# A change to a kernel

A Trainium2 kernel in raw Bass. Each change is traced through the code before it is run; then its result is given, and at the end why.

## The inputs

From the reference program:

~~~python
kernel_name = 'mk_prb_d1_jaxref_r4_a3a1dd'
~~~

The reference program's inputs, by name, type and shape:

~~~text
L0_attn_x: float32 [2, 2048, 256]
L0_attn_Wqk_t: float32 [256, 256]
L0_attn_Wv_t: float32 [256, 256]
L0_attn_Wo_t: float32 [256, 256]
L0_attn_tau_t: float32 [16, 1, 1]
L0_attn_Wqk_c: float32 [256, 256]
L0_attn_Wv_c: float32 [256, 256]
L0_attn_Wo_c: float32 [256, 256]
L0_attn_tau_c: float32 [8, 1, 1]
L0_attn_ln1_w: float32 [256]
L0_attn_ln1_b: float32 [256]
L0_attn_ln2_w: float32 [256]
L0_attn_ln2_b: float32 [256]
L0_attn_gamma1: float32 [256]
L0_attn_gamma2: float32 [256]
L0_ffn_router_W: float32 [256, 8]
L0_ffn_router_b: float32 [8]
L0_ffn_W1: float32 [8, 256, 1024]
L0_ffn_b1: float32 [8, 1024]
L0_ffn_W2: float32 [8, 1024, 256]
L0_ffn_b2: float32 [8, 256]
~~~

## The kernel

This version passes the check below. Parts that the changes do not touch are left out, as marked.

~~~python
from contextlib import ExitStack
import numpy as np
import concourse.bass as bass
from concourse import mybir
F32 = mybir.dt.float32
F32R = mybir.dt.float32r
I32 = mybir.dt.int32
U32 = mybir.dt.uint32
ALU = mybir.AluOpType
ACT = mybir.ActivationFunctionType
AX = mybir.AxisListType
P = 128
EPS = 1e-5
def at_least(eng, sem, value):
    if isinstance(value, int) and value <= 0:
        return
    eng.wait_ge(sem, value)
def apart(eng):
    eng.nop(nofuse=True)
def build(nc, x, Wqk_t, Wv_t, Wo_t, tau_t, Wqk_c, Wv_c, Wo_c, tau_c, ln1_w, ln1_b, ln2_w, ln2_b,
          gamma1, gamma2, router_W, router_b, W1, b1, W2, b2, out):
    NB, S, D = x.shape
    H = tau_t.shape[0]
    CH = tau_c.shape[0]
    DH = D // H
    CD = D // CH
    NE, _, F = W1.shape
    KC = D // P
    FC = F // P
    TOK = NB * S
    TILES = TOK // P
    TB = S // P
    GT = 4
    GROUPS = TILES // GT
    GN = GT * P
    GB = GROUPS // NB
    HC = P // DH
    SLOT_TILES = (TOK - NE) // P + NE
    VW = DH + 1
    NCHUNK = S // 512
    QK_SCALE = 1.0 / float(np.sqrt(DH))
    CQ_SCALE = 1.0 / float(np.sqrt(S))
    xt = x.rearrange("b (t p) d -> p (b t) d", p=P)
    outt = out.rearrange("b (t p) d -> p (b t) d", p=P)
    q_parts = nc.dram_tensor("q_parts", [2, NB * D, S], F32).ap()
    w_parts = nc.dram_tensor("w_parts", [2, NB * H, S], F32).ap()
    x_slots = nc.dram_tensor("x_slots", [SLOT_TILES * P, D], F32).ap()
    y_slots = nc.dram_tensor("y_slots", [SLOT_TILES * P, D], F32).ap()
    xn_rows = nc.dram_tensor("xn_rows", [P, TILES, D], F32).ap()
    b1_cols = nc.dram_tensor("b1_cols", [NE, P, FC], F32).ap()
    with ExitStack() as ctx:
        def sb(name, shape, dt=F32):
            return ctx.enter_context(nc.sbuf_tensor(name, shape, dt))
        def sem(name):
            return ctx.enter_context(nc.semaphore(name))
        ps = ctx.enter_context(nc.psum_tensor("ps", [P, 8, 512], F32))
# ... lines 57 to 68 stand in the diff
        wqkc = sb("wqkc", [P, KC, D])
        woc = sb("woc", [P, KC, D])
        wvcT = sb("wvcT", [P, KC, D])
        l1w = sb("l1w", [P, KC])
        l1b = sb("l1b", [P, KC])
        l2w = sb("l2w", [P, D])
        l2b = sb("l2b", [P, D])
        g1r = sb("g1r", [P, D])
        g2r = sb("g2r", [P, D])
        tau_e = sb("tau_e", [P, NB * H])
        tauc = sb("tauc", [P, KC])
        ones = sb("ones", [P, P])
        blockones = sb("blockones", [P, P])
        diag = sb("diag", [P, CD])
        gate = sb("gate", [P, TILES])
        pos_u = sb("pos_u", [P, TILES], U32)
        emap = sb("emap", [1, SLOT_TILES], I32)
        nhalf = sb("nhalf", [P, GT])
        mv1 = sb("mv1", [P, 2, GT, 2])
        mv2 = sb("mv2", [P, 2, GT, 2])
        st1 = sb("st1", [P, 2, GT, 6])
        ve1 = sb("ve1", [P, 2, GT])
        ve2 = sb("ve2", [P, 2, GT])
        rs1 = sb("rs1", [P, 2, GT])
        rs2 = sb("rs2", [P, 2, GT])
        xg = sb("xg", [P, 2, GT, D])
        mid = ctx.enter_context(ExitStack())
        stat = mid.enter_context(nc.sbuf_tensor("stat", [P, 2, S], F32R))
        mov = mid.enter_context(nc.sbuf_tensor("mov", [P, 2, S // 2], F32R))
        work = mid.enter_context(nc.sbuf_tensor("work", [P, 9952], F32))
        def views(area):
            at = [0]
            def take(shape, dt=F32):
                n = int(np.prod(shape))
                words = n if dt == F32 else n // 2
                v = area[:, at[0]:at[0] + words]
                at[0] += words
                assert at[0] <= area.shape[1], at[0]
                if dt != F32:
                    v = v.bitcast(dt)
                if len(shape) > 1:
                    names = "abcdef"[:len(shape)]
                    v = v.rearrange("p (" + " ".join(names) + ") -> p " + " ".join(names),
# ... lines 112 to 118 stand in the diff
        aT = take([2, KC, GN])
        qp = views(XN_REST)([2, 2, KC, GN])
        take = views(early[:, :])
        wqk = take([KC, D])
        wv = take([KC, D])
        wvc = take([KC, D])
        take = views(early[:, :])
        xs = take([3, D])
        b2s = take([3, D])
        take = views(work[:, :])
        Vh = take([2, TB, VW])
        lent = take([2 * 2 * GN])
        wp = views(lent)([2, 2, GN])
        take_b = views(lent)
        osb = take_b([2, 512])
        hT = take_b([FC, P])
# ... lines 135 to 141 stand in the diff
        qr = take_b([KC, GN])
        wf = take_b([GN])
        wr = take_b([GN])
        spare = take([3 * GN])
        take_b = views(spare)
        lg = take_b([TILES, NE])
        ex = take_b([TILES, NE])
        mask = take_b([TILES, NE])
        cnt = take_b([TILES, NE])
        cum = take_b([TILES, NE])
# ... lines 152 to 156 left out
        s32 = take([4, TILES])
# ... lines 158 to 166 left out
        b1T = take([NE * FC])
# ... lines 168 to 187 left out
        xn_kept = [sem("xn_kept0"), sem("xn_kept1")]
# ... lines 189 to 196 left out
        v_taken = sem("v_taken")
# ... lines 198 to 215 left out
        v_copied = sem("v_copied")
        tau_bits = tau_e[:, :].bitcast(I32)
        HALF = P // 2
        AUX = 3 * DH
# ... lines 220 to 224 left out
        def fill_stack(sp, i, hh):
            r0 = i * 2 * DH + hh * DH
            w = w_parts[:, bass.ds(i * 2 + hh, 1), :].rearrange("c h n -> (c h) n")
            for r in range(2):
                at = r * HALF
                for k, part in enumerate((0, 0, 1)):
                    sp.dma_start(stat_raw[at + k * DH:at + (k + 1) * DH, hh], q_parts[part, bass.ds(r0, DH), :]
                                 ).then_inc(stack_loaded[hh], 16)
                for k, part in enumerate((0, 1, 0)):
                    sp.dma_start(mov_raw[at + k * DH:at + (k + 1) * DH, hh].rearrange("d (k n) -> d k n", k=2),
                                 q_parts[part, bass.ds(r0, DH), :].rearrange("d (k r n) -> d r k n", r=2, k=2)[:, r]
                                 ).then_inc(stack_loaded[hh], 16)
                sp.dma_start(stat_raw[at + AUX + 2:at + AUX + 4, hh], w).then_inc(stack_loaded[hh], 16)
# ... lines 238 to 245 stand in the diff
            @block.sync
            def _(sp):
                def load_x(G, par):
                    at_least(sp, xn_ready, G - 1)
                    sp.dma_start(xg[:, par], xt[:, bass.ds(G * GT, GT), :]).then_inc(xload[par], 16)
                def keep(G, par):
                    sp.wait_ge(xn_ready, G + 1)
                    sp.dma_start(XN[:, bass.ds(G * GT, GT), :], xng[:, par]).then_inc(xn_kept[par], 16)
                    sp.dma_start(xn_rows[:, bass.ds(G * GT, GT), :], xng[:, par]).then_inc(xn_kept[par], 16)
                def store_q(G, par):
                    b, tok = G // GB, (G % GB) * GN
                    sp.wait_ge(q_split, G + 1)
                    for part in range(2):
                        sp.dma_start(q_parts[part, bass.ds(b * D, D), bass.ds(tok, GN)]
                                     .rearrange("(c p) n -> p c n", p=P), qp[:, par, part]).then_inc(q_stored[par], 16)
                def store_w(G, par):
                    b, tok = G // GB, (G % GB) * GN
                    sp.wait_ge(w_split, G + 1)
                    for c in range(KC):
                        sp.dma_start(w_parts[:, bass.ds(b * H + c * HC, HC), bass.ds(tok, GN)].rearrange("c h n -> h c n"),
# ... lines 266 to 277 left out
                for b in range(NB):
                    const(tau_e[:, b * H:(b + 1) * H], tau_t.rearrange("h a b -> (h a b)").partition_broadcast(P))
# ... lines 280 to 285 left out
                sp.dma_start(b1row[0:NE * FC], b1.rearrange("e (c p) -> (e c) p", p=P)).then_inc(turned_loaded, 16)
# ... lines 287 to 311 left out
            def _(pool):
                nc.gpsimd.memset(nhalf[:, :], -0.5)
                nc.gpsimd.memset(zero, 0.0).then_inc(zero_made, 1)
                nc.gpsimd.memset(ident[:, :], 0.0)
                nc.gpsimd.memset(ones[:, :], 1.0)
                nc.gpsimd.memset(tri, 1.0)
# ... lines 318 to 324 stand in the diff
                                        base=0, pattern=[[-1, P]], channel_multiplier=1)
                nc.gpsimd.affine_select(out=tri, in_=tri, compare_op=ALU.is_gt, fill=0.0,
                                        base=0, pattern=[[1, P]], channel_multiplier=-1)
                nc.gpsimd.affine_select(out=sel[:, 0:HC], in_=sel[:, 0:HC], compare_op=ALU.is_ge, fill=0.0,
                                        base=0, pattern=[[-DH, HC]], channel_multiplier=1)
# ... lines 330 to 334 left out
                nc.gpsimd.affine_select(out=sel[:, 0:HC], in_=sel[:, 0:HC], compare_op=ALU.is_ge, fill=0.0,
                                        base=DH - 1, pattern=[[DH, HC]], channel_multiplier=-1)
# ... lines 337 to 350 left out
                def back(G, par):
# ... lines 352 to 357 left out
                    at_least(pool, w_stored[par], 2 * 16 * (G // 2))
# ... lines 359 to 366 left out
                def group(G, par, last=False):
# ... lines 368 to 370 left out
                    if not isinstance(G, int) or G >= 2:
# ... lines 372 to 385 left out
                pool.wait_ge(v_taken, 2 * GB)
# ... lines 387 to 392 left out
            def _(dve):
                def stats_x(G, par):
# ... lines 395 to 407 left out
                    nc.vector.tensor_scalar(ve1[:, par], mv1[:, par, :, 1], EPS, None, ALU.add).then_inc(var1_ready, 1)
                def make_xn(G, par):
# ... lines 410 to 429 left out
                    nc.vector.tensor_scalar(ve2[:, par], mv2[:, par, :, 1], EPS, None, ALU.add).then_inc(var2_ready, 1)
# ... lines 431 to 463 left out
                nc.vector.tensor_tensor(lg, ps[:, 2, 0:TILES * NE].rearrange("p (t e) -> p t e", e=NE),
                                        rb.unsqueeze(1).broadcast_to([P, TILES, NE]), ALU.add).then_inc(lg_ready, 1)
# ... lines 466 to 478 left out
            def _(act):
                def take_turned(G, par, k):
                    act.wait_ge(tr_ready, 4 * G + k + 1)
                    if k == 0:
                        at_least(act, router_done, G - 1)
                    if k == 2:
                        at_least(act, v_ready, 2 * (G - 1))
                    if k < 2:
                        nc.scalar.copy(xnT[:, par, k], ps[:, k]).then_inc(tr_taken, 1)
# ... lines 488 to 490 left out
                def take_q(G, par):
                    for M in range(KC):
                        act.wait_ge(q_ready, 2 * G + M + 1)
                        if M == 0:
                            at_least(act, q_split, G)
                            at_least(act, w_ready, G)
                        nc.scalar.activation(sq[:, M], ps[:, 3 + M], ACT.Square)
                        nc.scalar.copy(qf[:, M], ps[:, 3 + M]).then_inc(q_taken, 1)
# ... lines 499 to 507 stand in the diff
                    nc.scalar.copy(wf[0:64], ps[0:64, 7]).then_inc(w_taken, 1)
                def group(G, par, last=False):
                    take_q(G, par)
                    if not last:
# ... lines 512 to 531 left out
                nc.scalar.copy(b1T, ps[:, 0, 0:NE * FC]).then_inc(b1_copied, 1)
                nc.scalar.copy(wvcT[:, :, :], ps[:, 1].rearrange("p (a b) -> p a b", a=KC))
            @block.tensor
            def _(pe):
                def turn(G, par, k):
# ... lines 537 to 541 left out
                    at_least(pe, tr_taken, 4 * G + k - 1)
                    for t in range(GT):
                        last = nc.tensor.transpose(ps[:, k % 2, t * P:(t + 1) * P],
                                                   src[:, par, t, (k % 2) * P:(k % 2 + 1) * P], ident[:, :])
                    last.then_inc(tr_ready, 1)
                def router(G, par):
                    pe.wait_ge(tr_taken, 4 * G + 2)
                    for t in range(GT):
                        for c in range(KC):
                            last = nc.tensor.matmul(ps[:, 2, bass.ds((G * GT + t) * NE, NE)],
# ... lines 552 to 554 left out
                def product_q(G, par):
                    pe.wait_ge(tr_taken, 4 * G + 4)
                    for M in range(KC):
                        at_least(pe, q_taken, 2 * (G - 1) + M + 1)
# ... lines 559 to 570 left out
                def product_w(G):
                    pe.wait_ge(q_taken, 2 * G + 2)
                    at_least(pe, w_taken, G)
# ... lines 574 to 603 left out
                nc.tensor.transpose(ps[:, 0, 0:NE * FC], b1row[0:NE * FC], ident[0:NE * FC, 0:NE * FC])
                for d in range(KC):
                    for k in range(KC):
                        last = nc.tensor.transpose(ps[:, 1, (d * KC + k) * P:(d * KC + k + 1) * P],
                                                   wvc[:, k, d * P:(d + 1) * P], ident[:, :])
                last.then_inc(b1_turned, 1)
        take_w = views(XNW[:, :])
        w1s = take_w([3, KC, F])
        w2s = take_w([3, FC, D])
        b1s = take([3, FC])
        take_s = views(spare)
        xsT = take_s([3, KC, P])
        ysb = take_s([3, D])
        PAIRS = NB * H // 2
# ... lines 618 to 624 stand in the diff
        logits_ready = sem("logits_ready")
        probs_ready = sem("probs_ready")
        av_done = sem("av_done")
        o_cleared = sem("o_cleared")
        o_copied = sem("o_copied")
        rec_ready = sem("rec_ready")
        ring_ready = sem("ring_ready")
        ring_taken = sem("ring_taken")
        y_ready = sem("y_ready")
        y_taken = sem("y_taken")
        y_stored = [sem(f"y_stored{k}") for k in range(3)]
        scattered = sem("scattered")
        def ring_base(i, experts):
            if isinstance(i, int) and i == 0:
                return 0
# ... lines 640 to 667 stand in the diff
            return RING + (first + k) % 2
        x_again = [sem("x_again0"), sem("x_again1")]
        xn_back = sem("xn_back")
        with nc.Block() as block:
            @block.sync
            def _(sp):
                def load_stack(i, hh):
                    at_least(sp, logits_ready, 2 * (STEPS * (i - 1) + TB * (hh + 1)))
                    fill_stack(sp, i, hh)
                def load_tile(i, tt):
                    n = 3 * (i - FIRST) + tt
                    at_least(sp, y_taken, n - 2)
                    e = sp.value_load(emap[0:1, bass.ds(n, 1)], min_val=0, max_val=NE - 1)
                    def get(dst, src):
                        sp.dma_start(dst, src).then_inc(tile_loaded[tt], 16)
                    get(xs[:, tt], x_slots[bass.ds(n * P, P), :])
                    get(w1s[:, tt], W1[bass.ds(e, 1)].rearrange("e (c p) f -> p (e c) f", p=P))
                    get(b1s[:, tt], b1_cols[bass.ds(e, 1)].rearrange("e p c -> (e p) c"))
                    get(w2s[:, tt], W2[bass.ds(e, 1)].rearrange("e (c p) n -> p (e c) n", p=P))
                    get(b2s[:, tt], b2[bass.ds(e, 1), :].broadcast_to([P, D]))
# ... lines 688 to 702 left out
                for i in range(FIRST - 1):
# ... lines 704 to 707 left out
                sp.wait_ge(scattered, 16 * TILES)
                for tt in range(3):
                    load_tile(FIRST, tt)
                load_stack(FIRST, 0)
                load_stack(FIRST, 1)
# ... lines 713 to 722 left out
                for tt, groups in ((0, (0, 1, 6, 7)), (1, (2, 3)), (2, (4, 5))):
                    sp.wait_ge(y_taken, 3 * (PAIRS - 1 - FIRST) + tt + 1)
                    for G in groups:
                        at = slice(G * GT, (G + 1) * GT)
                        sp.dma_start(XN[:, at], xn_rows[:, at]).then_inc(xn_back, 16)
            @block.gpsimd
            def _(pool):
                def copy_v(i, hh):
                    at_least(pool, av_done, STEPS * (i - 1) + TB * (hh + 1))
                    apart(pool)
                    fill_v(i, hh)
                def store_y(i, tt):
                    n = 3 * (i - FIRST) + tt
                    pool.wait_ge(y_taken, n + 1)
                    pool.dma_start(y_slots[bass.ds(n * P, P), :], ysb[:, tt]).then_inc(y_stored[tt], 16)
                pool.wait_ge(routed, 1)
                pool.wait_ge(slots_zeroed, 16)
                for par in range(2):
                    pool.wait_ge(xn_kept[par], 32 * GROUPS // 2)
                for t in range(TILES):
                    if t == TILES // 2:
                        copy_v(1, 0)
                    nc.gpsimd.indirect_dma_start(x_slots, bass.IndirectOffsetOnAxis(ap=pos_u[:, t:t + 1], axis=0),
                                                 XN[:, t], None).then_inc(scattered, 16)
                copy_v(1, 1)
                for i in range(2, FIRST + 1):
                    copy_v(i, 0)
                    copy_v(i, 1)
                with pool.Fori(FIRST, PAIRS - 1) as i:
# ... lines 752 to 756 left out
                for tt in range(3):
                    store_y(PAIRS - 1, tt)
                for tt in range(3):
                    pool.wait_ge(y_stored[tt], 16 * (PAIRS - FIRST))
            @block.scalar
            def _(act):
                head_scale = act.alloc_register("head_scale")
                def body(i, route=False):
                    for s in range(STEPS):
                        g = STEPS * i + s
                        if route and s == 2:
                            act.wait_ge(logits_shifted, 1)
                            nc.scalar.activation(ex, lg, ACT.Exp).then_inc(logits_exp, 1)
                        if s % TB == 0:
                            act.reg_load(head_scale, tau_bits[0:1, bass.ds(2 * i + s // TB, 1)])
# ... lines 772 to 779 stand in the diff
                act.wait_ge(scales_made, 1)
                body(0, route=True)
                with act.Fori(1, PAIRS) as i:
                    body(i)
            @block.vector
            def _(dve):
                nc.vector.memset(ps[:, AV], 0.0).then_inc(o_cleared, 1)
                def take_o(i, hh):
                    head = 2 * i + hh
                    dve.wait_ge(av_done, TB * (head + 1))
                    nc.vector.tensor_copy(osb[:, hh], ps[:, AV]).then_inc(o_copied, 1)
                def norm(i, experts, use, hh, shift):
                    head = 2 * (i + shift) + hh
                    k = use[("o", hh, shift)]
                    t4 = ps[:, bank(i, k)].rearrange("p (k j c) -> p j k c", k=4, j=NCHUNK)
                    dve.wait_ge(ring_ready, ring_base(i, experts) + k + 1)
                    r = rec[:, hh].rearrange("p (j k) -> p j k", j=NCHUNK)
# ... lines 797 to 831 stand in the diff
                    ins.then_inc(dve_route_step, 1)
                    dve.wait_ge(dve_route_step, n[0])
                def over_experts(v):
                    return v.unsqueeze(2).broadcast_to([P, TILES, NE])
                def over_tiles(v):
                    return v.unsqueeze(1).broadcast_to([P, TILES, NE])
# ... lines 838 to 842 left out
                mark(nc.vector.tensor_reduce(sm, ex, AX.X, ALU.add))
# ... lines 844 to 849 left out
                mark(nc.vector.tensor_scalar(s8[:, 0], io_e, float(NE), None, ALU.add))
                mark(nc.vector.scalar_tensor_tensor(lg, lg, -float(NE), over_tiles(s8[:, 0]), ALU.mult, ALU.add))
# ... lines 852 to 854 left out
                mark(nc.vector.tensor_copy(cnt, ps[:, Y, TILES * NE:2 * TILES * NE].rearrange("p (t e) -> p t e", e=NE)))
                for e in range(NE):
                    last = nc.vector.tensor_tensor_scan(cum[:, :, e], ones[:, 0:TILES], cnt[:, :, e], 0.0,
                                                        ALU.mult, ALU.add)
                mark(last)
                mark(nc.vector.tensor_scalar(s8[:, 1], cum[:, TILES - 1], float(P - 1), None, ALU.add))
# ... lines 861 to 863 left out
                mark(nc.vector.tensor_tensor_scan(s8[:, 3], ones[:, 0:NE], s8[:, 2], 0.0, ALU.mult, ALU.add))
# ... lines 865 to 867 left out
                mark(nc.vector.tensor_tensor(cum, cum, over_tiles(s8[:, 5]), ALU.add))
                mark(nc.vector.tensor_tensor(cum, ps[:, Y, 0:TILES * NE].rearrange("p (t e) -> p t e", e=NE), cum, ALU.add))
                mark(nc.vector.tensor_tensor(cum, cum, mask, ALU.mult))
                mark(nc.vector.tensor_reduce(mx, cum, AX.X, ALU.add))
# ... lines 872 to 874 left out
                mark(nc.vector.tensor_reduce(ek1[0:1], ek[0:1], AX.X, ALU.add))
                mark(nc.vector.tensor_scalar(ek1[0:1], ek1[0:1], float(NE - 1), None, ALU.min))
                mark(nc.vector.tensor_copy(emap[:, :], ek1[0:1]))
                nc.vector.tensor_copy(pos_u[:, :], mx).then_inc(routed, 1)
                dve.wait_ge(late_loaded, 16 * N_LATE)
                mark(nc.vector.tensor_tensor(wo[:, :, :], wo[:, :, :],
# ... lines 881 to 892 stand in the diff
            def _(pe):
                def logits(i, s):
                    hh, m = s // TB, s % TB
                    g = STEPS * i + s
                    if m == 0:
                        pe.wait_ge(stack_loaded[hh], 16 * STACK_DMAS * (i + 1))
                    for half in range(2):
                        at_least(pe, probs_ready, 2 * g + half - 1)
                        for r in range(2):
                            rows = slice(r * HALF, r * HALF + ROWS)
                            last = nc.tensor.matmul(ps[:, 2 * half + r], stat[rows, hh, m * P:(m + 1) * P],
                                                    mov[rows, hh, half * 512:(half + 1) * 512], start=True, stop=True,
                                                    tile_position=(r * HALF, 0))
                        last.then_inc(logits_ready, 1)
                def values(i, s):
                    hh, m = s // TB, s % TB
                    g = STEPS * i + s
                    if m == 0:
                        pe.wait_ge(v_copied, 2 * i + hh + 1)
                        at_least(pe, o_copied, 2 * i + hh)
# ... lines 913 to 919 stand in the diff
                    pe.wait_ge(o_copied, 2 * (i + shift) + hh + 1)
                    for c in range(4):
# ... lines 922 to 934 stand in the diff
                            picks, n = mask.rearrange("p t e -> p (t e)"), TILES * NE
# ... lines 936 to 979 stand in the diff
        late = sb("late", [P, 15616])
        take = views(late[:, :])
        AT = take([2, KC, GN])
        a2g = take([2, GT, D])
        a2T = take([KC, TOK])
        a2s = take([2, KC, GN])
        take_m = views(XN_REST)
        gram = take_m([NB, KC, D])
        t1 = take_m([NB, KC, D])
        rr = take_m([NB, KC, D])
        mb = take_m([NB, KC, D])
        pblk = take([NB, KC, P])
        dd = take([NB, KC, CD])
        dm = take([NB, KC, CD])
        ll = take([NB, KC, CD])
        c4 = take([NB, 3, KC])
# ... lines 996 to 1035 left out
        with nc.Block() as block:
            @block.sync
            def _(sp):
                def load(G, par):
                    sp.wait_ge(x_added, G - 1)
                    sp.dma_start(xg[:, par], xt[:, bass.ds(G * GT, GT), :]).then_inc(x_again[par], 16)
                def store(G):
                    sp.wait_ge(fin_taken, 2 * G + 2)
                    sp.dma_start(outt[:, bass.ds(G * GT, GT), :], XN[:, bass.ds(G * GT, GT)]).then_inc(out_stored, 16)
# ... lines 1045 to 1051 left out
            def _(pool):
# ... lines 1053 to 1055 left out
                def add_x(G, par):
# ... lines 1057 to 1059 left out
                    nc.gpsimd.tensor_tensor(xv, xv, xg[:, par], ALU.add).then_inc(x_added, 1)
# ... lines 1061 to 1071 left out
            def _(act):
                def take_at(G, par):
                    for c in range(KC):
# ... lines 1075 to 1077 left out
                        nc.scalar.copy(AT[:, par, c], ps[:, c]).then_inc(ring3_taken, 1)
                def take_a2(G, par):
                    for c in range(KC):
                        act.wait_ge(ring3_ready, use_a2(G) + c + 1)
                        nc.scalar.copy(a2T[:, c, bass.ds(G * GN, GN)], ps[:, c]).then_inc(ring3_taken, 1)
# ... lines 1083 to 1085 left out
                def take_gram(b):
                    act.wait_ge(gram_done, GB * (b + 1))
                    bank = ps[:, 4 + b].rearrange("p (c n) -> p c n", c=KC)
                    nc.scalar.copy(gram[:, b], bank).then_inc(gram_copied, 1)
                    act.wait_ge(corner_turned, b + 1)
                    nc.scalar.copy(gram[:, b, 1, 0:P], bank[:, 1, 0:P]).then_inc(gram_copied, 1)
                def take_t(b):
                    act.wait_ge(t_ready, b + 1)
                    nc.scalar.copy(t1[:, b].rearrange("p c n -> p (c n)"), ps[:, T_BANK[b]]).then_inc(t_copied, 1)
# ... lines 1095 to 1097 left out
                def take_r(b):
                    act.wait_ge(r_ready, b + 1)
                    nc.scalar.copy(rr[:, b].rearrange("p c n -> p (c n)"), ps[:, R_BANK[b]]).then_inc(r_copied, 1)
                def stage_f(G, par):
                    at_least(act, fin_ready, 2 * (G - 1))
                    nc.scalar.copy(a2s[:, par], a2T[:, :, bass.ds(G * GN, GN)]).then_inc(staged, 1)
# ... lines 1104 to 1128 left out
            def _(dve):
# ... lines 1130 to 1141 left out
                def make_x1(G, par):
                    for k in range(2):
                        dve.wait_ge(wo_ready, 2 * G + k + 1)
                        xv = XN[:, bass.ds(G * GT + 2 * k, 2)]
                        nc.vector.tensor_tensor(xv, ps[:, 2 + k].rearrange("p (t d) -> p t d", t=2), xv,
                                                ALU.add).then_inc(x1_ready, 1)
# ... lines 1148 to 1156 left out
                    nc.vector.tensor_scalar(ve1[:, par], mv1[:, par, :, 1], EPS, None, ALU.add).then_inc(var3_ready, 1)
# ... lines 1158 to 1172 left out
                def mark(ins):
                    n[0] += 1
                    ins.then_inc(alg_step, 1)
# ... lines 1176 to 1214 left out
                def final(G, par):
                    add_expert(G, par)
                    for k in range(2):
                        dve.wait_ge(fin_ready, 2 * G + k + 1)
                        xv = XN[:, bass.ds(G * GT + 2 * k, 2)]
                        nc.vector.tensor_tensor(xv, ps[:, FIN[par] + k].rearrange("p (t d) -> p t d", t=2), xv,
                                                ALU.add).then_inc(fin_taken, 1)
# ... lines 1222 to 1237 left out
                dve.wait_ge(gathered, 16 * TILES)
# ... lines 1239 to 1248 left out
                        final(2 * it + par, par)
            @block.tensor
            def _(pe):
                def turn_a(G):
                    b, t0 = G // GB, (G % GB) * GT
# ... lines 1254 to 1260 stand in the diff
                    pe.wait_ge(ring3_taken, use_a(G) + 2)
                    for k in range(2):
                        at_least(pe, x1_ready, 2 * (G - 1) + k + 1)
                        for t in range(2):
                            for c in range(KC):
# ... lines 1266 to 1269 left out
                def turn_a2(G, par):
                    pe.wait_ge(a2_ready, G + 1)
                    for c in range(KC):
                        pe.wait_ge(ring3_taken, use_a2(G) + c - 1)
                        for t in range(GT):
                            last = nc.tensor.transpose(ps[:, c, t * P:(t + 1) * P], a2g[:, par, t, c * P:(c + 1) * P],
                                                       ident[:, :])
                        last.then_inc(ring3_ready, 1)
                def gram_of(G, par):
                    pe.wait_ge(a2_ready, G + 1)
                    bank = ps[:, 4 + G // GB]
                    for t in range(GT):
                        nc.tensor.matmul(bank[:, 0:D], a2g[:, par, t, 0:P], a2g[:, par, t],
                                         start=False, stop=False, skip_group_check=True)
                        last = nc.tensor.matmul(bank[:, D + P:2 * D], a2g[:, par, t, P:D], a2g[:, par, t, P:D],
                                                start=False, stop=False, skip_group_check=True)
                    last.then_inc(gram_done, 1)
                def corner(b):
                    pe.wait_ge(gram_copied, 2 * b + 1)
                    nc.tensor.transpose(ps[:, 4 + b, D:D + P], gram[:, b, 0, P:D], ident[:, :]).then_inc(corner_turned, 1)
# ... lines 1290 to 1296 left out
                def product_dots(b):
                    pe.wait_ge(t_copied, b + 1)
                    at_least(pe, alg_shifted, b)
# ... lines 1300 to 1399 left out
~~~

## The check

Each version is built for the chip and then run in the instruction-level simulator with its race detector on. The run must end, and the outputs must be finite and agree with the reference within bounds. A version can fail by a data race, a semaphore race, a deadlock, NaN or inf, wrong values, a read of memory that it has not written, or a refusal by the build. The simulator fills memory that was never written with NaN and refuses most reads of bytes that still belong to an earlier tile.

## Change 1, to the kernel above

~~~diff
--- before.py
+++ after.py
@@ -57,12 +57,11 @@
         XNW = sb("XNW", [P, 3 * 2 * KC * F])
         XN = XNW[:, 0:TILES * D].rearrange("p (t d) -> p t d", t=TILES)
         XN_REST = XNW[:, TILES * D:]
-        Aflat = sb("A", [P, NB * H * TB * DH])
-        A_heads = Aflat[:, :].rearrange("p (b t h d) -> p b t h d", b=NB, t=TB, h=H)
-        A_rows = Aflat[:, :].rearrange("p (b t n) -> p b t n", b=NB, t=TB)
-        Vflat = sb("V", [P, NB * H * TB * VW])
-        V = Vflat[:, :].rearrange("p (h m d) -> p h m d", h=NB * H, m=TB)
-        YG = Vflat[:, 0:TILES * D].rearrange("p (t d) -> p t d", t=TILES)
+        shared = sb("shared", [P, TILES * D])
+        Vflat = sb("V", [P, NB * TB * D])
+        V = Vflat[:, :].rearrange("p (b m h d) -> p b m h d", b=NB, m=TB, h=H)
+        A_rows = Vflat[:, :].rearrange("p (b t n) -> p b t n", b=NB, t=TB)
+        YG = shared[:, :].rearrange("p (t d) -> p t d", t=TILES)
         ident = sb("ident", [P, P])
         early = sb("early", [P, 3 * KC * D])
         wo = sb("wo", [P, KC, D])
@@ -112,7 +111,9 @@
                                     **{k: s for k, s in zip(names, shape)})
                 return v
             return take
-        take = views(Aflat[:, :])
+        DEEP = 4
+        probs = views(shared[:, :])([DEEP, S])
+        take = views(shared[:, :])
         xng = take([2, GT, D])
         zg = take([2, GT, D])
         xnT = take([2, KC, GN])
@@ -135,7 +136,6 @@
         rec = take([2, TB])
         scale = take([2])
         big = take([2 * S])
-        probs = big.rearrange("p (a b) -> p a b", a=2)
         take_b = views(big)
         qf = take_b([KC, GN])
         sq = take_b([KC, GN])
@@ -238,8 +238,9 @@
                 sp.dma_start(mov_raw[at + AUX:at + AUX + 2, hh].rearrange("d (k n) -> d k n", k=2),
                              w.rearrange("d (k r n) -> d r k n", r=2, k=2)[:, r]).then_inc(stack_loaded[hh], 16)
         def fill_v(i, hh):
-            nc.gpsimd.tensor_copy(Vh[:, hh], V[:, bass.ds(2 * i + hh, 1)].rearrange("p h m d -> p (h m) d")
-                                  ).then_inc(v_copied, 1)
+            head = 2 * i + hh
+            nc.gpsimd.tensor_copy(Vh[:, hh, :, 0:DH], V[:, bass.ds(head // H, 1), :, bass.ds(head % H, 1)]
+                                  .rearrange("p b m h d -> p (b h m) d")).then_inc(v_copied, 1)
         N_CONST = 8 + NB
         N_LATE = 7 + CH
         with nc.Block() as block:
@@ -318,7 +319,7 @@
                 nc.gpsimd.memset(sel[:, 0:HC], -0.5)
                 nc.gpsimd.memset(sel[:, HC:], 0.0)
                 nc.gpsimd.memset(blockones[:, :], 1.0)
-                nc.gpsimd.memset(V[:, :, :, DH:VW], 1.0)
+                nc.gpsimd.memset(Vh[:, :, :, DH:VW], 1.0)
                 nc.gpsimd.iota(io_i[0:1], pattern=[[1, SLOT_TILES]], base=0, channel_multiplier=0).then_inc(pool_step, 1)
                 pool.wait_ge(pool_step, 1)
                 nc.gpsimd.affine_select(out=ident[:, :], in_=ident[:, :], compare_op=ALU.not_equal, fill=1.0,
@@ -499,9 +500,8 @@
                 def take_v(G, k):
                     b, m0 = G // GB, (G % GB) * GT
                     act.wait_ge(v_ready, 2 * G + k + 1)
-                    nc.scalar.copy(
-                        V[:, bass.ds(b * H, H), bass.ds(m0 + 2 * k, 2), 0:DH].rearrange("p h m d -> p m h d"),
-                        ps[:, 5 + k].rearrange("p (m h d) -> p m h d", m=2, h=H)).then_inc(v_taken, 1)
+                    nc.scalar.copy(A_rows[:, bass.ds(b, 1), bass.ds(m0 + 2 * k, 2)].rearrange("p b m n -> p (b m n)"),
+                                   ps[:, 5 + k]).then_inc(v_taken, 1)
                 def take_w(G, par):
                     act.wait_ge(w_ready, G + 1)
                     at_least(act, w_split, G)
@@ -618,7 +618,7 @@
         STEPS = 2 * TB
         FIRST = PAIRS - SLOT_TILES // 3
         assert SLOT_TILES == 3 * (PAIRS - FIRST)
-        SUBS = 10
+        ROUNDS = STEPS // 2
         TILE_DMAS = 5
         AV, Y, RING = 4, 5, 6
         tile_loaded = [sem(f"tile_loaded{k}") for k in range(3)]
@@ -640,28 +640,30 @@
             if not experts:
                 return 2 * i - 1
             return 2 * FIRST - 1 + 32 * (i - FIRST)
-        def plan(i, experts):
-            steps = []
-            for s in range(STEPS):
-                uses = []
-                if experts and s < 3 * SUBS:
-                    sub = s % SUBS
-                    if sub == 0:
-                        uses += [("x", s // SUBS, 0), ("x", s // SUBS, 1)]
-                    elif sub <= FC:
-                        uses += [("h", s // SUBS, sub - 1)]
-                if s == 1 and not (isinstance(i, int) and i == 0):
-                    uses += [("o", 1, -1)]
-                if s == TB + 1:
-                    uses += [("o", 0, 0)]
-                steps.append(uses)
+        def plain_plan(i):
+            steps = [[] for _ in range(STEPS)]
+            if not (isinstance(i, int) and i == 0):
+                steps[1].append(("o", 1, -1))
+            steps[TB + 1].append(("o", 0, 0))
             return steps
+        def expert_plan():
+            rounds = [[] for _ in range(ROUNDS)]
+            for tt in range(3):
+                at = 5 * tt
+                rounds[at] += [("x", tt, 0), ("x", tt, 1)]
+                for r in range(4):
+                    rounds[at + 1 + r] += [("h", tt, 2 * r), ("h", tt, 2 * r + 1)]
+                    rounds[at + 2 + r] += [("y", tt, 2 * r), ("y", tt, 2 * r + 1)]
+            rounds[0].append(("o", 1, -1))
+            rounds[ROUNDS // 2].append(("o", 0, 0))
+            return [sorted(r, key=lambda u: "xhyo".index(u[0])) for r in rounds]
         def use_numbers(uses_by_step):
             table, k = {}, 0
             for uses in uses_by_step:
                 for u in uses:
-                    table[u] = k
-                    k += 1
+                    if u[0] != "y":
+                        table[u] = k
+                        k += 1
             return table
         def bank(i, k):
             first = 0 if isinstance(i, int) and i == 0 else 1
@@ -772,8 +774,8 @@
                         for half in range(2):
                             act.wait_ge(logits_ready, 2 * g + half + 1)
                             if half == 0:
-                                at_least(act, av_done, g - 1)
-                            nc.scalar.activation(probs[:, s % 2, half * 1024:(half + 1) * 1024],
+                                at_least(act, av_done, g - DEEP + 1)
+                            nc.scalar.activation(probs[:, s % DEEP, half * 1024:(half + 1) * 1024],
                                                  ps[:, 2 * half:2 * half + 2].rearrange("p a b -> p (a b)"),
                                                  ACT.Exp, scale=head_scale
                                                  ).then_inc(probs_ready, 1)
@@ -797,35 +799,46 @@
                     nc.vector.reciprocal(r, t4[:, :, :, DH]).then_inc(rec_ready, 1)
                     dve.wait_ge(rec_ready, head + 1)
                     nc.vector.tensor_tensor(
-                        A_heads[:, bass.ds(head // H, 1), :, bass.ds(head % H, 1)]
+                        V[:, bass.ds(head // H, 1), :, bass.ds(head % H, 1)]
                         .rearrange("p b (j k) h d -> p (b h j) k d", j=NCHUNK),
                         t4[:, :, :, 0:DH], r.unsqueeze(3).broadcast_to([P, NCHUNK, 4, DH]), ALU.mult
                     ).then_inc(ring_taken, 1)
-                def body(i, experts):
-                    uses = plan(i, experts)
+                def plain_body(i):
+                    uses = plain_plan(i)
                     use = use_numbers(uses)
                     for s in range(STEPS):
                         if s == 0 and not (isinstance(i, int) and i == 0):
                             take_o(i - 1, 1)
                         if s == TB:
                             take_o(i, 0)
-                        for u in uses[s]:
+                        for kind, a, b in uses[s]:
+                            norm(i, False, use, a, b)
+                def expert_body(i):
+                    rounds = expert_plan()
+                    use = use_numbers(rounds)
+                    for n in range(ROUNDS):
+                        if n == 0:
+                            take_o(i - 1, 1)
+                        if n == ROUNDS // 2:
+                            take_o(i, 0)
+                        for u in rounds[n]:
                             kind, a, b = u
-                            k = use[u]
                             if kind == "o":
-                                norm(i, experts, use, a, b)
-                                continue
-                            dve.wait_ge(ring_ready, ring_base(i, experts) + k + 1)
-                            if kind == "x":
-                                nc.vector.tensor_copy(xsT[:, a, b], ps[:, bank(i, k), 0:P]).then_inc(ring_taken, 1)
+                                norm(i, True, use, a, b)
+                            elif kind == "y":
+                                if b == FC - 1:
+                                    dve.wait_ge(y_ready, 3 * (i - FIRST) + a + 1)
+                                    at_least(dve, y_stored[a], 16 * (i - FIRST))
+                                    nc.vector.tensor_tensor(ysb[:, a], ps[:, Y, 0:D], b2s[:, a], ALU.add
+                                                            ).then_inc(y_taken, 1)
                             else:
-                                nc.vector.tensor_scalar(hT[:, b], ps[:, bank(i, k), 0:P], b1s[:, a, b:b + 1], 0.0,
-                                                        ALU.add, ALU.max).then_inc(ring_taken, 1)
-                        if experts and s < 3 * SUBS and s % SUBS == SUBS - 1:
-                            tt = s // SUBS
-                            dve.wait_ge(y_ready, 3 * (i - FIRST) + tt + 1)
-                            at_least(dve, y_stored[tt], 16 * (i - FIRST))
-                            nc.vector.tensor_tensor(ysb[:, tt], ps[:, Y, 0:D], b2s[:, tt], ALU.add).then_inc(y_taken, 1)
+                                k = use[u]
+                                dve.wait_ge(ring_ready, ring_base(i, True) + k + 1)
+                                if kind == "x":
+                                    nc.vector.tensor_copy(xsT[:, a, b], ps[:, bank(i, k), 0:P]).then_inc(ring_taken, 1)
+                                else:
+                                    nc.vector.tensor_scalar(hT[:, b], ps[:, bank(i, k), 0:P], b1s[:, a, b:b + 1], 0.0,
+                                                            ALU.add, ALU.max).then_inc(ring_taken, 1)
                 n = [0]
                 def mark(ins):
                     n[0] += 1
@@ -881,12 +894,12 @@
                                              g1r[:, :].unsqueeze(1).broadcast_to([P, KC, D]), ALU.mult))
                 mark(nc.vector.tensor_scalar(tauc[:, :], tauc[:, :], CQ_SCALE, None, ALU.mult))
                 mark(nc.vector.tensor_reduce(diag[:, :], ident[:, :].rearrange("p (a b) -> p b a", b=CD), AX.X, ALU.add))
-                body(0, False)
+                plain_body(0)
                 with dve.Fori(1, FIRST) as i:
-                    body(i, False)
-                body(FIRST, True)
+                    plain_body(i)
+                expert_body(FIRST)
                 with dve.Fori(FIRST + 1, PAIRS) as i:
-                    body(i, True)
+                    expert_body(i)
                 take_o(PAIRS - 1, 1)
                 norm(PAIRS, True, {("o", 1, -1): 0}, 1, -1)
             @block.tensor
@@ -913,7 +926,7 @@
                     pe.wait_ge(probs_ready, 2 * g + 2)
                     for j in range(NCHUNK):
                         last = nc.tensor.matmul(ps[32 * j:32 * j + VW, AV], Vh[:, hh, m],
-                                                probs[:, s % 2, j * 512:(j + 1) * 512],
+                                                probs[:, s % DEEP, j * 512:(j + 1) * 512],
                                                 start=(m == 0), stop=(m == TB - 1), tile_position=(0, 32 * j))
                     last.then_inc(av_done, 1)
                 def turn_o(i, k, hh, shift):
@@ -922,13 +935,13 @@
                         last = nc.tensor.transpose(ps[:, bank(i, k), c * P:(c + 1) * P],
                                                    osb[:, hh, c * P:(c + 1) * P], ident[:, :])
                     last.then_inc(ring_ready, 1)
-                def body(i, experts, last_one=False, route=False):
-                    uses = plan(i, experts)
+                def plain_body(i, route=False):
+                    uses = plain_plan(i)
                     use = use_numbers(uses)
                     for s in range(STEPS):
                         if s + 1 < STEPS:
                             logits(i, s + 1)
-                        elif not last_one:
+                        else:
                             logits(i + 1, 0)
                         if route and s == 10:
                             pe.wait_ge(mask_ready, 1)
@@ -936,44 +949,59 @@
                             nc.tensor.matmul(ps[:, Y, 0:n], tri, picks, start=True, stop=True)
                             nc.tensor.matmul(ps[:, Y, n:2 * n], ones[:, :], picks, start=True, stop=True
                                              ).then_inc(ranks_ready, 1)
-                        sub, tt = s % SUBS, s // SUBS
                         for u in uses[s]:
-                            kind, a, b = u
-                            k = use[u]
-                            at_least(pe, ring_taken, ring_base(i, experts) + k - 1)
-                            if kind == "o":
-                                turn_o(i, k, a, b)
-                            elif kind == "x":
-                                if b == 0:
-                                    pe.wait_ge(tile_loaded[a], 16 * TILE_DMAS * (i - FIRST + 1))
-                                nc.tensor.transpose(ps[:, bank(i, k), 0:P], xs[:, a, b * P:(b + 1) * P],
-                                                    ident[:, :]).then_inc(ring_ready, 1)
-                            else:
-                                if b == 0:
-                                    pe.wait_ge(ring_taken, ring_base(i, experts) + use[("x", a, 1)] + 1)
-                                for c in range(KC):
-                                    last = nc.tensor.matmul(ps[:, bank(i, k), 0:P], w1s[:, a, c, b * P:(b + 1) * P],
-                                                            xsT[:, a, c], start=(c == 0), stop=(c == KC - 1))
-                                last.then_inc(ring_ready, 1)
-                        if experts and tt < 3 and sub >= 2:
-                            c = sub - 2
-                            pe.wait_ge(ring_taken, ring_base(i, experts) + use[("h", tt, c)] + 1)
-                            if c == 0:
-                                at_least(pe, y_taken, 3 * (i - FIRST) + tt)
-                            ins = nc.tensor.matmul(ps[:, Y, 0:D], hT[:, c], w2s[:, tt, c],
-                                                   start=(c == 0), stop=(c == FC - 1))
-                            if c == FC - 1:
-                                ins.then_inc(y_ready, 1)
+                            at_least(pe, ring_taken, ring_base(i, False) + use[u] - 1)
+                            turn_o(i, use[u], u[1], u[2])
                         values(i, s)
+                def expert(i, u, use):
+                    kind, a, b = u
+                    if kind == "y":
+                        pe.wait_ge(ring_taken, ring_base(i, True) + use[("h", a, b)] + 1)
+                        if b == 0:
+                            at_least(pe, y_taken, 3 * (i - FIRST) + a)
+                        ins = nc.tensor.matmul(ps[:, Y, 0:D], hT[:, b], w2s[:, a, b],
+                                               start=(b == 0), stop=(b == FC - 1))
+                        if b == FC - 1:
+                            ins.then_inc(y_ready, 1)
+                        return
+                    k = use[u]
+                    at_least(pe, ring_taken, ring_base(i, True) + k - 1)
+                    if kind == "o":
+                        turn_o(i, k, a, b)
+                    elif kind == "x":
+                        if b == 0:
+                            pe.wait_ge(tile_loaded[a], 16 * TILE_DMAS * (i - FIRST + 1))
+                        nc.tensor.transpose(ps[:, bank(i, k), 0:P], xs[:, a, b * P:(b + 1) * P],
+                                            ident[:, :]).then_inc(ring_ready, 1)
+                    else:
+                        if b == 0:
+                            pe.wait_ge(ring_taken, ring_base(i, True) + use[("x", a, 1)] + 1)
+                        for c in range(KC):
+                            last = nc.tensor.matmul(ps[:, bank(i, k), 0:P], w1s[:, a, c, b * P:(b + 1) * P],
+                                                    xsT[:, a, c], start=(c == 0), stop=(c == KC - 1))
+                        last.then_inc(ring_ready, 1)
+                def expert_body(i, last_one=False):
+                    rounds = expert_plan()
+                    use = use_numbers(rounds)
+                    for n in range(ROUNDS):
+                        logits(i, 2 * n + 1)
+                        for u in rounds[n]:
+                            expert(i, u, use)
+                        if n + 1 < ROUNDS:
+                            logits(i, 2 * n + 2)
+                        elif not last_one:
+                            logits(i + 1, 0)
+                        values(i, 2 * n)
+                        values(i, 2 * n + 1)
                 logits(0, 0)
                 pe.wait_ge(o_cleared, 1)
-                body(0, False, route=True)
+                plain_body(0, route=True)
                 with pe.Fori(1, FIRST) as i:
-                    body(i, False)
-                body(FIRST, True)
+                    plain_body(i)
+                expert_body(FIRST)
                 with pe.Fori(FIRST + 1, PAIRS - 1) as i:
-                    body(i, True)
-                body(PAIRS - 1, True, True)
+                    expert_body(i)
+                expert_body(PAIRS - 1, True)
                 at_least(pe, ring_taken, ring_base(PAIRS, True) - 1)
                 turn_o(PAIRS, 0, 1, -1)
         mid.close()
@@ -1254,7 +1282,8 @@
                     for c in range(KC):
                         at_least(pe, ring3_taken, use_a(G) + c - 1)
                         for t in range(GT):
-                            last = nc.tensor.transpose(ps[:, c, t * P:(t + 1) * P], A_rows[:, b, t0 + t, c * P:(c + 1) * P],
+                            last = nc.tensor.transpose(ps[:, c, t * P:(t + 1) * P],
+                                                       A_rows[:, b, t0 + t, c * P:(c + 1) * P],
                                                        ident[:, :])
                         last.then_inc(ring3_ready, 1)
                 def project(G, par):
~~~

### Trace

1. The diff, hunk by hunk.
- 57: `A` is replaced by `shared` [P, TILES*D]. `V` loses its ones column and becomes [b, m, h, d]. `A_rows` now views `Vflat`, and `YG` views `shared`.
- 112: `DEEP = 4`. `probs` [4, S] is placed on `shared`, over `xng`, `zg`, `xnT` and `aT`.
- 135: `probs` leaves `big`.
- 238: `fill_v` copies into `Vh[:, hh, :, 0:DH]` only.
- 318: the ones memset moves from `V` to `Vh[:, :, :, DH:VW]`.
- 499: `take_v` copies `ps[:, 5 + k]` flat into `A_rows`.
- 618, 640: `ROUNDS`, `plain_plan` and `expert_plan` are added; "y" uses get no ring number.
- 772: the exp waits `av_done >= g - DEEP + 1` and writes slot `s % DEEP`.
- 797: `norm` writes `V`; the DVE bodies are split.
- 881, 913, 922, 936: calls, the `values` slot, and the PE bodies with two steps per round.
- 1254: formatting only.

2. Shapes. The groups 0 to 7 give GROUPS = 8, TILES = 32, TOK = 4096. Four 32-partition chunks in `values` give NCHUNK = 4, S = 2048, so NB = 2, TB = 16, STEPS = 32, ROUNDS = 16. A bank viewed as `t=2` of D gives D = 256, KC = 2. The old `SUBS = 10` with `c = sub - 2` gives FC = 8. `lg` to `cum` fit `spare` of 1536 words, so 160·NE ≤ 1536. SLOT_TILES divisible by 3 fits NE = 8, SLOT_TILES = 39, PAIRS − FIRST = 13, and H = 16, DH = 16, PAIRS = 16, FIRST = 3.

3. Space. `shared` has 8192 words, as `A` had (2·16·16·16). `V` shrinks from 8704 to 8192 words. `probs` needs 4·2048 = 8192, and the assert holds exactly. The early views are four of 2048 words, 8192 again. SBUF use falls.

4. Operands. `take_v` writes two m rows of 256 words against a 512-word bank, in order (m, h, d), which matches `V`. `fill_v` groups `(b h m)` with b and h of size 1, giving [P, 16, 16] against `Vh[:, hh, :, 0:DH]`. It is SBUF to SBUF on GpSimd, which is legal. `head // H` and `head % H` on a loop register were already used by `norm`. The memset writes the ones column, and later fills never touch it, so each `Vh` byte has a writer before `values`.

5. `probs` over the early buffers: who still reads `xng` when the first exp writes? In the first block `keep` issues `sp.dma_start(XN[...], xng[:, par]).then_inc(xn_kept[par], 16)` and the same into `xn_rows`. `xng` is words 0 to 2047 of `shared`, which is exactly `probs[:, 0]`. Parity 0 is the first half and parity 1 the second.

6. The writer is the exp at i = 0, s = 0. ACT waits `scales_made`, then `logits_ready >= 1`; `av_done >= -3` is skipped. `logits(0, 0)` waits `stack_loaded[0]`, a different DMA's semaphore. The Trainium skill, DMA: Bandwidth & Descriptors, states that completion is not FIFO per issuing engine, and that only a DMA's own full count means its transfer is finished. A stack load from the same SP queue is therefore not shown to cover the keeps of groups 6 and 7.

7. Is there a wait on `xn_kept` ahead of that exp? The only printed one is in the second block, `pool.wait_ge(xn_kept[par], 32 * GROUPS // 2)`, value 128. It stands after `pool.wait_ge(routed, 1)`. `routed` needs `ranks_ready`, issued by PE at s == 10 of pair 0, so it comes long after `probs[:, 0]` is written. In the old code the first writer of these bytes was `norm` of head 0 at s = 17. That write did not follow the pool wait by any printed line either: PE's `values(0, 16)` needs only `v_copied >= 2`, from the first block. So the old code relied on something unprinted. The DVE `make_xn` waits (410 to 429) and the end of the first SP body (287 to 311) are left out. The printed lines neither order the exp after the keeps nor exclude such an order; the matter stays open.

8. Slot reuse of `probs`. Exp g overwrites the slot read by `values(g − 4)`, whose completion makes `av_done = g − 3`. The wait is `g − 3`: g = 4 waits for 1, g = 32 for 29, g = 511 for 508. STEPS is a multiple of 4, so slots continue across pairs.

9. PE order in a round n: `logits(2n+1)`, experts, `logits(2n+2)`, `values(2n)`, `values(2n+1)`. `logits(2n+2)` half 0 waits `probs_ready >= 2g − 1`, the first half of exp 2n+1. That exp needs `av_done >= 2n − 2`, issued in round n − 1. With four slots no cycle forms here.

10. `norm` now overwrites `V` of the same head. The chain is `fill_v`, `v_copied`, `values` at m == 0, `av_done`, `take_o`, `o_copied`, `turn_o`, `ring_ready`, `norm`. The read of head k therefore completes before its overwrite. Other heads occupy disjoint 16-word columns. The first-block call of `fill_v(0, ·)` follows `pool.wait_ge(v_taken, 2 * GB)`, which is 8: batch 0 complete.

11. Ring counts. Each tile has 2 "x" and 8 "h", so 30 plus 2 "o" is 32, matching `ring_base`. Round 0 holds x0 = 0, x1 = 1, o = 2. PE `turn_o` needs `o_copied` for head 2i − 1; DVE does `take_o(i − 1, 1)` first, needing only `av_done` from the previous pair. In round 8, `take_o(i, 0)` needs `values(i, 15)` from round 7, already issued. PE's h waits in that round need only uses that DVE takes by round 7, before it.

12. `hT` and bank Y. In round 5 the order is x(1,0), x(1,1), y(0,6), y(0,7). DVE then adds y and raises `y_taken`; y(1,0) in round 7 waits for it. h(1,0) in round 6 rewrites `hT[:, 0]` after its `ring_ready`, from a matmul issued after y(0,0). The Trainium skill, TensorE: Matmul & The Clock Gate, states that matmuls complete in program order, which closes this. The last tile ends in round 10 + 5 = 15.

13. Stacks. `load_stack(i, 0)` waits for the logits of step 15 of pair i − 1, issued in round 7; `logits(i, 0)` comes in round 15. `load_tile` for tt = 2 needs y(2,7) taken, in round 15 of the previous pair, and is used in round 10. y(2,7) precedes `logits(i+1, 0)` in PE order, so even an SP wait on it ahead of a stack load resolves.

14. Third block. `YG` moves onto `shared`, last read by `values` in the second block, whose completion DVE observed through `av_done`. The gather and any waits ahead of it are left out. In the old code the gather into `Vflat` followed pool's own reads; now it depends on pool following PE's last `values`, for which no printed line exists beyond the block boundary.

15. Weighing. Counts, shapes, space and the reordered schedule close. Two accesses stay unclosed by printed lines: exp into `probs[:, 0]` against the keep DMAs, and the gather into `YG` against the last `values`. Both cross a block boundary, where every other buffer of this kernel is also handed over (`late` over `mid`, `Vh`), except those handed over inside a block, as `V` is to `norm`. The riskiest new access that is printed in full, `norm` into `V`, is closed by `dve.wait_ge(ring_ready, ...)`. No fault follows from the printed lines, so the version is expected to pass, with a data race on `xng` as the main risk.

Verdict before the run: it passes the check (chance of passing: 62 in 100).

### Result

The version failed with a data race.

~~~text
RaceCondition: Single-core race (core 0)
WRITE(shared) without proper synchronization with prior op READ(shared) that updates xn_kept1 to 128, but this WRITE only waited on xn_kept1 >= 96. The prior op is SDMA packets on HWDGE queue of SP (qSPDynamicHW) engines 0,1,2,3,4,5,6,7,8,9,10,11,12,13,14,15 (#73 on engine 0).
Prior Instruction I-218 :  SP DMACopy out=[dt.float32@xn_rows_set+7168:[[8192, 128], [1, 1024]]] in=[dt.float32@shared_set+1024:[[8192, 128], [1, 1024]]] queue=qSPDynamicHW mode=Copy oob_is_err=True cce_op=AluOpType.bypass single_packet=False ant_dge_precooked=True  update:S[xn_kept1]+=16
Current Instruction I-2166 : ACT Activation wait:S[logits_ready]>=2 out=[dt.float32@shared_set+1024:[[8192, 128], [1, 1024]]] in=[dt.float32@ps_set+1024:[[4096, 128], [1, 1024]], 0, R[Activation_head_scale], 0] func=ActivationFunctionType.Exp  update:S[probs_ready]++1
~~~

## Trying a fix

Steps 5 to 7 already name the exp over the keep DMAs. I-218 is group 7's `xn_rows` copy, taking `xn_kept1` to 128; I-2166 is half 1 of a step-0 exp, at words 1024 to 2047, with only 96 covered. ACT must wait for 128 on both parities before its first exp. Step 14's gather gets an `av_done` wait on pool.

~~~diff
--- before.py
+++ after.py
@@ -761,4 +761,5 @@
                 for tt in range(3):
                     pool.wait_ge(y_stored[tt], 16 * (PAIRS - FIRST))
+                pool.wait_ge(av_done, STEPS * PAIRS)
             @block.scalar
             def _(act):
@@ -781,4 +782,6 @@
                                                  ).then_inc(probs_ready, 1)
                 act.wait_ge(scales_made, 1)
+                for par in range(2):
+                    act.wait_ge(xn_kept[par], 32 * GROUPS // 2)
                 body(0, route=True)
                 with act.Fori(1, PAIRS) as i:
~~~

Each parity has four groups of two DMAs at 16, so 128 is the full count, and the keeps never depend on the second block's exps: no cycle. Later exps follow on ACT. `av_done` ends at STEPS * PAIRS = 512, which `take_o` of the last head also awaits, so the pool wait resolves. The remaining risk is a second fault behind this one, in left-out readers of the early buffers or in `norm` overwriting `V`. Chance of passing: 77 in 100.

The patched version passed the check.

The run confirms that the exp race is gone and that no other fault shows in the simulator; the patched version was not run on a chip. The full count, 128, on both parities cures it and keeps the moved `probs` and `DEEP`. ACT's exps now start after the keeps. The message names only `xn_kept1`, so it does not show that ACT must also wait on `xn_kept0`, as the try says. The pool's `av_done` wait is not proven: no message asked for it, and it supposes that pool issues the gather, a left-out line. It may be more order than needed.

## Why change 1 failed

The rule is that a write over bytes which a DMA reads must be ordered after that read; where nothing else orders an engine's write, that DMA's full completion count must come ahead of it, directly or through another engine. It comes from the message and agrees with the Trainium skill, DMA: Bandwidth & Descriptors. Before the change the exp wrote `big`, which `keep` never reads; what ordered `norm`'s later write over `xng` is not printed. Whether a read can be that late on a chip is not shown (not run).

The trace in hindsight. Step 7 left the pair with "the matter stays open". Step 15 then set it aside with "Both cross a block boundary, where every other buffer of this kernel is also handed over", and assumed without checking that a boundary covers DMAs in flight. The printed code argued otherwise: the second block itself has `pool.wait_ge(xn_kept[par], 32 * GROUPS // 2)`, and ACT's printed start waits only on `scales_made` and `logits_ready`.

Step 6 was too broad. Within one queue of one DMA engine a later packet's write comes after an earlier packet's read; by the message, no such order covered this read here. In step 9, `av_done >= 2n − 2` comes from round n − 2, not n − 1.

As to the second suspicion, `YG` against the last `values`: the failing run's message reports only the race on `xng`, and the patched version waits for `av_done` on pool. The passing run does not tell whether the block boundary alone would have been enough.

To carry over. When a buffer is moved over bytes that an earlier block's DMA reads, find, on the path to the first new writer, a wait for the count to which the last such DMA brings its semaphore, or another order that covers the read. A wait for that count on another engine in the later block is a sign that the block boundary does not supply it.
